# A change to a kernel

A Trainium2 kernel in raw Bass. Each change is traced through the code before it is run; then its result is given, and at the end why.

## The inputs

From the reference program:

~~~python
kernel_name = 'mk_decoder_preln_d1_seqx_r8_2435d9'
~~~

The reference program's inputs, by name, type and shape:

~~~text
x: float32 [1, 1024, 128]
ctx_1024: float32 [1, 6404, 128]
mask_BxSxS2_ik0: int32 [1, 1024, 6404]
L0_attn_W_q: float32 [128, 128]
L0_attn_W_k: float32 [128, 128]
L0_attn_W_v: float32 [128, 128]
L0_attn_W_o: float32 [128, 128]
L0_attn_W_down_kv: float32 [128, 32]
L0_attn_W_up_k: float32 [32, 128]
L0_attn_W_up_v: float32 [32, 128]
L0_xattn_W: float32 [128, 128]
L0_xattn_b: float32 [128]
L0_ffn_w_gate: float32 [352, 128]
L0_ffn_w_up: float32 [352, 128]
L0_ffn_w_down: float32 [128, 352]
~~~

## The kernel

This version passes the check below. Parts that the changes do not touch are left out, as marked.

~~~python
from contextlib import ExitStack
import numpy as np
import concourse.bass as bass
from concourse import mybir
ALU = mybir.AluOpType
ACT = mybir.ActivationFunctionType
AX = mybir.AxisListType
F32 = mybir.dt.float32
BF16 = mybir.dt.bfloat16
I32 = mybir.dt.int32
F32R = mybir.dt.float32r
ONE_ONE = float(np.uint32(0x3F803F80).view(np.float32))
P = 128
BANK = 512
HEADS = 16
# ... lines 16 to 19 left out
PARTS = 3
SHIFT_ROW = 96
MATH_ROWS = 96
FULL_ROWS = SHIFT_ROW + PARTS
HG = 4
VW = 32
def decoder_layer(nc, x, ctx, mask, w_q, w_k, w_v, w_o, w_down_kv, w_up_k, w_up_v,
                  xw, xb, w_gate, w_up, w_down, out):
    S, D = x.shape[1], x.shape[2]
    S2 = ctx.shape[1]
    DL = w_down_kv.shape[1]
    FF = w_gate.shape[0]
    HD = D // HEADS
    NT = S // P
    NG = HEADS // HG
    NH = S // BANK
    TPB = BANK // P
# ... lines 37 to 39 left out
    NC = -(-S2 // BANK)
    MP = 2 * BANK
    NMP = -(-S2 // MP)
    NF = -(-FF // P)
    SCALE = float(D) ** -0.5
    MID_TOKEN = S // 2
# ... lines 46 to 56 stand in the diff
        def sem(name):
# ... lines 58 to 64 stand in the diff
        wuk_sb = sb("wuk_sb", [DL, D]); wuv_sb = sb("wuv_sb", [DL, D])
        xw_sb = sb("xw_sb", [P, D]); xwT = sb("xwT", [P, D]); xb_sb = sb("xb_sb", [P, 1])
        half_neg = sb("half_neg", [P, NT])
        ones_rows = sb("ones_rows", [P, P], BF16)
        wg_raw = sb("wg_raw", [P, 2 * NF, D])
        wd_raw = sb("wd_raw", [P, FF])
        wguT = sb("wguT", [P, 2, FF])
        wdT = sb("wdT", [P, NF, D])
# ... lines 73 to 86 stand in the diff
        qc = sb("qc", [P, 2, P])
        qc_hi = sb("qc_hi", [P, 2, P], F32R); qc_lo = sb("qc_lo", [P, 2, P], F32R)
        xqT = sb("xqT", [P, P]); hT = sb("hT", [P, NF, P])
        f_small = sb("f_small", [P, 2, 32])
        NB = 3
        OPW = HG * S
        with ExitStack() as self_stack:
            def sb1(name, shape, dt=F32):
                return self_stack.enter_context(nc.sbuf_tensor(name, shape, dt))
            ops = [sb1(f"operands_{b}", [P, 4, HG, S], BF16) for b in range(NB)]
            probs = sb1("probs", [P, 2 * HG, BANK])
            oT = sb1("oT", [P, NG * NH, BANK])
            v_ext = sb1("v_ext", [P, NT, HEADS, VW])
            decay = sb1("decay", [P, 2 * S - P])
        OPB = 4 * HG * S // 2
        logits_0 = sb("logits_0", [P, S2])
        pT = sb("pT", [P, 3, BANK]); sb("pad_0", [P, OPB - S2 - 3 * BANK])
        mem = sb("mem", [P, NK, D])
        fa = sb("fa", [P, 4, FF]); sb("pad_1", [P, OPB - NK * D - 4 * FF])
        memT_hi = sb("memT_hi", [P, NK * P], F32R)
        fb = sb("fb", [P, 4, FF]); sb("pad_2", [P, OPB - NK * D - 4 * FF])
        logits_1 = sb("logits_1", [P, S2]); sb("pad_3", [P, 16 * BANK - S2])
        NRING = 4
        mring = sb("mring", [P, NRING, MP], I32)
# ... lines 111 to 117 stand in the diff
        flat = lambda a: a.rearrange("p a b -> p (a b)")
        e_minus, e_plus = flat(probs[:, 0:2, :]), flat(probs[:, 2:4, :])
        scaled = [flat(probs[:, 4:6, :]), flat(probs[:, 6:8, :])]
        qT, kT, kvT, latT = flat(oT[:, 0:2, :]), flat(oT[:, 2:4, :]), flat(oT[:, 4:6, :]), flat(oT[0:DL, 6:8, :])
        parts_sb = ops[1][:, 0:PARTS, :, :].rearrange("p w h n -> p (w h) n").rearrange("p (w a) n -> p w a n", w=4)
        iota_i = ops[2][:, 0, 0:4, :].rearrange("p h n -> p (h n)")[:, 0:2 * (2 * S - P)].bitcast(I32)
        iota_d = ops[2][:, 1, 0:4, :].rearrange("p h n -> p (h n)")[:, 0:2 * (2 * S - P)].bitcast(I32)
        s_x = sem("x_loaded"); s_w = sem("weights_loaded"); s_mem = sem("mem_loaded"); s_fw = sem("ffn_loaded")
        s_ident = sem("ident_ready"); s_iota = sem("iota_ready"); s_iota2 = sem("iota_clamped")
        s_tab = sem("tables_ready"); s_zero = sem("operands_cleared"); s_pool = sem("pool_chain"); s_ones = sem("ones_rows_ready")
        s_var = sem("variance_ready"); s_rstd = sem("rstd_ready"); s_xn = sem("xn_ready")
# ... lines 129 to 135 stand in the diff
        s_mT = sem("maxT_ready"); s_sp = sem("shift_split"); s_sh = [sem("shift_loaded_0"), sem("shift_loaded_1")]
        s_dr = sem("diag_scores_ready"); s_dd = sem("diag_decayed")
        s_st = sem("scoresT_ready"); s_p = sem("probs_ready"); s_pv = sem("pv_block_done"); s_ot = sem("oT_taken")
        s_o1 = sem("o_rows_ready"); s_o2 = sem("attn_rows_ready"); s_o3 = sem("attnT_psum"); s_o4 = sem("attnT_ready")
        s_o5 = sem("wo_ready"); s_o6 = sem("x2_var_ready"); s_o7 = sem("x2_rstd_ready"); s_o8 = sem("x2n_ready")
        s_o9 = sem("x2nT_psum"); s_o10 = sem("x2nT_ready"); s_qb = sem("qc_biased"); s_q1 = sem("qc_psum"); s_q2 = sem("qc_ready")
        s_ql = sem("qc_low_ready"); s_mlo = sem("memT_low_ready"); s_mhi = sem("memT_high_ready"); s_dg = sem("diagT_ready")
        s_mk = [sem(f"mask_loaded_{i}") for i in range(NRING)]
        s_ma = sem("mask_added_ready"); s_mu = sem("mask_used")
        s_lg = sem("logits_ready"); s_lt = sem("logits_taken"); s_nm = sem("neg_max_ready")
        s_e = sem("exp_done"); s_pt = sem("pT_psum"); s_pc = sem("pT_ready"); s_ov = sem("pv_chunk_done")
        s_x3 = sem("x3_ready")
        s_fwq = sem("ffn_weight_quantized"); s_fwt = sem("ffn_weightT_psum"); s_fwc = sem("ffn_weightT_taken")
        s_f1 = sem("x3_var_ready"); s_f2 = sem("x3_rstd_ready"); s_f3 = sem("xq_ready"); s_f4 = sem("xqT_psum")
        s_f5 = sem("xqT_ready"); s_f6 = sem("gate_up_ready"); s_f7 = sem("tanh_ready"); s_f8 = sem("hq_ready")
# ... lines 151 to 164 stand in the diff
        @block.sync
        def _(sp):
            sp.dma_start(x_sb[:, :, :], x[0].rearrange("(t p) d -> p t d", p=P)).then_inc(s_x, 16)
            for dst, src in ((wq_sb, w_q), (wk_sb, w_k), (wv_sb, w_v), (wdn_sb, w_down_kv),
# ... lines 169 to 209 stand in the diff
                    if n == 0:
                        sp.wait_ge(s_pv, NG * BLKS)
                    if n >= NRING:
                        sp.wait_ge(s_mu, n - NRING + 1)
                    w = min(MP, S2 - m * MP)
                    sp.dma_start(mring[:, n % NRING, 0:w],
                                 mask[0, t * P:(t + 1) * P, m * MP:m * MP + w]).then_inc(s_mk[n % NRING], 16)
                if t >= 3:
                    store(sp, t - 3)
            for t in range(NT - 2, NT):
                store(sp, t)
            sp.wait_ge(s_out, 16 * NT)
        @block.gpsimd
        def _(pool):
# ... lines 224 to 233 left out
            pool.iota(iota_i[:, 0:S], pattern=[[1, S]], base=-MID_TOKEN, channel_multiplier=0).then_inc(s_iota, 1)
            pool.wait_ge(s_iota, 1)
            pool.iota(iota_d[:, :], pattern=[[-1, 2 * S - P]], base=S - P, channel_multiplier=1).then_inc(s_iota, 1)
            pool.wait_ge(s_iota, 2)
            pool.wait_ge(s_var, 1)
            pool.tensor_tensor(rstd[:, :], mv[:, :, 1], half_neg[:, :], ALU.pow).then_inc(s_rstd, 1)
            pool.wait_ge(s_rstd, 1)
# ... lines 241 to 254 stand in the diff
            pool.wait_ge(s_prep_ev, 3)
            fixed_rows(2)
            pool.dma_start(wd_raw[:, :], w_down).then_inc(s_fw, 16)
            for i, w in enumerate((w_gate, w_up)):
                full = FF // P
                pool.dma_start(wg_raw[:, i * NF:i * NF + full, :],
                               w[0:full * P].rearrange("(t p) d -> p t d", p=P)).then_inc(s_fw, 16)
                pool.dma_start(wg_raw[0:FF - full * P, i * NF + full, :], w[full * P:FF]).then_inc(s_fw, 16)
            def rstd_of(t, ready, done):
                pool.wait_ge(ready, t + 1)
                pool.tensor_tensor(rstd[:, t:t + 1], mv[:, t, 1:2], half_neg[:, t:t + 1], ALU.pow).then_inc(done, 1)
                pool.wait_ge(done, t + 1)
            for t in range(2):
                rstd_of(t, s_o6, s_o7)
            def mask_piece(n):
                w = min(MP, S2 - (n % NMP) * MP)
                pool.wait_ge(s_mk[n % NRING], 16 * (n // NRING + 1))
                src = mring[:, n % NRING, 0:w]
                pool.tensor_scalar(src.bitcast(F32), src, -1.0, -NEG, ALU.add, ALU.mult).then_inc(s_ma, 1)
                pool.wait_ge(s_ma, n + 1)
            for n in range(NMP + 1 + LEAD // 2):
                mask_piece(n)
            n += 1
            for t in range(NT):
                for m in range(NMP):
                    if m == 2 and t >= 1:
                        rstd_of(t - 1, s_f1, s_f2)
                    if m == 2 and t + 2 < NT:
                        rstd_of(t + 2, s_o6, s_o7)
                    if n < NT * NMP:
                        mask_piece(n)
                        n += 1
            rstd_of(NT - 1, s_f1, s_f2)
        @block.scalar
        def _(act):
            act.wait_ge(s_iota, 1)
            act.activation(e_minus, iota_i[:, 0:S], ACT.Exp, scale=-LAMBDA_DECAY).then_inc(s_tab, 1)
            act.activation(e_plus, iota_i[:, 0:S], ACT.Exp, scale=LAMBDA_DECAY).then_inc(s_tab, 1)
            act.wait_ge(s_iota2, 1)
            act.activation(decay[:, :], decay[:, :], ACT.Exp, scale=2 * LAMBDA_DECAY).then_inc(s_tab, 1)
            def take(n, dst, src, scale=1.0):
                act.wait_ge(s_prep_pe, n)
                act.activation(dst, src, ACT.Copy, scale=scale).then_inc(s_prep_ev, 1)
            two = lambda b: PS[:, b:b + 2, :].rearrange("p a b -> p (a b)")
            take(1, xT[:, :], two(0))
            take(2, qT, two(2), SCALE)
            take(3, kvT, two(4))
            take(4, latT, two(6)[0:DL])
            take(5, kT, two(0))
# ... lines 304 to 306 left out
            for t2 in range(2):
                last = act.activation(v_ext[:, t2 * TPB:(t2 + 1) * TPB, :, 0:HD].rearrange("p t h d -> p (t h) d"),
                                      PS[:, 2 + t2, :].rearrange("p (h d) -> p h d", d=HD), ACT.Copy)
            last.then_inc(s_prep_ev, 1)
            take(7, xwT[:, :], PS[:, 4, 0:P])
            for w0 in (0, 2):
                for w in (w0, w0 + 1):
                    act.wait_ge(s_scaled, w + 1)
                    act.activation(parts_sb[:, w, 0, :], scaled[w % 2], ACT.Copy).then_inc(s_hi, 1)
                for w in (w0, w0 + 1):
                    act.wait_ge(s_rem, w + 1)
                    act.activation(parts_sb[:, w, 1, :], scaled[w % 2], ACT.Copy).then_inc(s_mid, 1)
            act.wait_ge(s_mt, 1)
            act.activation(diagT[:, :], PS[:, 7, 0:P], ACT.Copy).then_inc(s_dg, 1)
            def take_oT(half):
                act.wait_ge(s_pv, NT * (half + 1))
                act.activation(oT[:, half, :], PS[:, 3, :], ACT.Copy).then_inc(s_ot, 1)
            for g in range(NG):
                for b in range(BLKS):
                    gb = g * BLKS + b
                    for h in range(HG):
                        u = gb * HG + h
                        act.wait_ge(s_st, u + 1)
                        if gb >= 2 and h == 0:
                            act.wait_ge(s_pv, gb - 1)
                        act.activation(probs[:, (gb % 2) * HG + h, :], PS[:, u % 3, :], ACT.Exp).then_inc(s_p, 1)
# ... lines 333 to 335 left out
            def attn_step(t, c):
                if c == 1:
                    act.wait_ge(s_o3, t + 1)
                    act.activation(turnT[:, 0, :], PS[:, 6, 0:P], ACT.Copy).then_inc(s_o4, 1)
                if c == 5:
                    act.wait_ge(s_o9, t + 1)
                    act.activation(turnT[:, 1, :], PS[:, 6, 2 * P:3 * P], ACT.Copy).then_inc(s_o10, 1)
                if c == 6:
                    act.wait_ge(s_q1, t + 1)
                    if t >= 2:
                        act.wait_ge(s_lg, NC * (t - 1))
                    act.activation(qc[:, t % 2, :], PS[:, 6, 3 * P:4 * P], ACT.Identity,
                                   bias=xb_sb[:, 0:1]).then_inc(s_qb, 1)
                    act.wait_ge(s_qb, t + 1)
                    act.activation(qc_hi[:, t % 2, :], qc[:, t % 2, :], ACT.Copy).then_inc(s_q2, 1)
# ... lines 351 to 356 left out
            def take_pT(t, c):
                n = t * NC + c
                act.wait_ge(s_pt, n + 1)
                if n >= 3:
                    act.wait_ge(s_ov, n - 2)
                full = [k for k, kw in tiles_of(c) if kw == P]
                o = len(full) * P
                last = act.activation(pT[:, n % 3, 0:o], PS[:, 2 + n % 2, 0:o], ACT.Copy)
                if len(full) < len(tiles_of(c)):
                    last = act.activation(pT[0:KREM, n % 3, o:o + P], PS[0:KREM, 2 + n % 2, o:o + P], ACT.Copy)
                last.then_inc(s_pc, 1)
# ... lines 368 to 378 left out
            def ffn_step(t, c):
# ... lines 380 to 385 left out
                if c == 9:
                    act.wait_ge(s_f9, t + 1)
                    for j in range(NF):
# ... lines 389 to 404 stand in the diff
                        ffn_weight(c)
                    if t >= 1:
                        ffn_step(t - 1, c)
            for c in range(NC):
                ffn_step(NT - 1, c)
        @block.vector
        def _(dve):
# ... lines 412 to 417 left out
            link(dve.memset(v_ext[:, :, :, HD:HD + 1], 1.0))
            def moments(t, src):
                link(dve.bn_stats(stats[:, t, :], src))
# ... lines 421 to 433 left out
            last.then_inc(s_xn, 1)
            dve.wait_ge(s_iota, 2)
            dve.tensor_scalar(decay[:, :], iota_d[:, :], 0.0, None, ALU.min).then_inc(s_iota2, 1)
# ... lines 437 to 448 stand in the diff
                    dve.tensor_tensor(scaled[w % 2], scaled[w % 2], parts_sb[:, w, 0, :], ALU.subtract).then_inc(s_rem, 1)
                for w in (w0, w0 + 1):
# ... lines 451 to 457 stand in the diff
                dve.tensor_tensor_reduce(out=rows, in0=rows,
                                         in1=decay[:, off:off + S], scale=1.0, scalar=-3.0e38,
                                         op0=ALU.mult, op1=ALU.max,
                                         accum_out=row_max[:, mu:mu + 1]).then_inc(s_mxd, 1)
            def mem_parts(c):
                k0, kw = chunk(c)
                src = PS[:, 4 + c % 4, 0:kw]
                dve.wait_ge(s_mt, c + 2)
                if c == 0:
                    dve.wait_ge(s_st, 3 * HG * BLKS)
                dve.tensor_copy(memT_hi[:, k0:k0 + kw], src).then_inc(s_mhi, 1)
                dve.wait_ge(s_mhi, c + 1)
                dve.tensor_tensor(memT_lo[:, k0:k0 + kw], src, memT_hi[:, k0:k0 + kw].bitcast(F32),
                                  ALU.subtract).then_inc(s_mlo, 1)
            def shift_split(g):
                dve.wait_ge(s_mT, g + 1)
                src = PS[0:UNITS, 4, 0:P]
                if g >= 1:
                    dve.wait_ge(s_sh[(g - 1) % 2], 16 * 2 * PARTS * ((g - 1) // 2 + 1))
                link(dve.tensor_scalar(shift_parts[:, 0, :], src, -1.0, None, ALU.mult))
                link(dve.scalar_tensor_tensor(shift_r[:, 0, :], src, -1.0, shift_parts[:, 0, :], ALU.mult, ALU.subtract))
                link(dve.tensor_copy(shift_parts[:, 1, :], shift_r[:, 0, :]))
                dve.tensor_tensor(shift_parts[:, 2, :], shift_r[:, 0, :], shift_parts[:, 1, :], ALU.subtract).then_inc(s_sp, 1)
            dve.wait_ge(s_tab, 3)
            dve.wait_ge(s_dg, 1)
            for mu in range(UNITS):
                max_unit(mu)
            shift_split(0)
            for mu in range(UNITS, UNITS + MAX_LEAD):
                max_unit(mu)
            nd = 0
            for gb in range(NG * BLKS):
                b = gb % BLKS
                for h in range(HG):
# ... lines 492 to 512 stand in the diff
                dve.wait_ge(s_o2, t + 1)
            def attn_step(t, c):
                if c == 2:
                    dve.wait_ge(s_o5, t + 1)
                    link(dve.tensor_tensor(x_sb[:, t, :], x_sb[:, t, :], PS[:, 6, P:2 * P], ALU.add))
                    moments(t, x_sb[:, t, :])
                    dve.tensor_scalar(mv[:, t, 1:2], mv[:, t, 1:2], LN_EPS, None, ALU.add).then_inc(s_o6, 1)
                if c == 4:
                    dve.wait_ge(s_o7, t + 1)
                    dve.tensor_scalar(xn[:, t, :], x_sb[:, t, :], mv[:, t, 0:1], rstd[:, t:t + 1],
                                      ALU.subtract, ALU.mult).then_inc(s_o8, 1)
                if c == 7:
                    dve.wait_ge(s_q2, t + 1)
                    dve.tensor_tensor(qc_lo[:, t % 2, :], qc[:, t % 2, :], qc_hi[:, t % 2, :].bitcast(F32),
                                      ALU.subtract).then_inc(s_ql, 1)
            def masked(n):
                t, c = n // NC, n % NC
# ... lines 530 to 533 left out
                if t >= 2:
                    dve.wait_ge(s_pt, n - 2 * NC + 1)
                elif n == 0:
                    dve.wait_ge(s_st, NG * HG * BLKS)
                elif n == NC:
                    dve.wait_ge(s_o1, NT)
                mk = mring[:, m % NRING, (c % 2) * BANK:(c % 2) * BANK + kw].bitcast(F32)
# ... lines 541 to 549 left out
            def finish_tile(t):
# ... lines 551 to 553 left out
                dve.wait_ge(s_ov, NC * (t + 1))
# ... lines 555 to 575 left out
            def ffn_weight(n):
                if n == 0:
                    dve.wait_ge(s_fw, 80)
                if n < 2 * NF:
                    rows = min(P, FF - (n % NF) * P)
                    quantize(wg_raw[0:rows, n, :], wg_raw[0:rows, n, :], rows, D // BLOCK, s_fwq)
# ... lines 582 to 584 left out
            def ffn_step(t, c):
# ... lines 586 to 604 left out
                    quantize(fb[:, 2, :], fb[:, 1, :], P, FF // BLOCK, s_f8, (0,))
                if c == 8:
                    quantize(fb[:, 2, :], fb[:, 1, :], P, FF // BLOCK, s_f8, (1,))
# ... lines 608 to 617 stand in the diff
                    if t == 0 and c < 2 * NF + 1:
                        ffn_weight(c)
                    if c == 0 and t >= 1:
                        finish_tile(t - 1)
                    if t + 2 < NT:
                        attn_step(t + 2, c)
                    if t >= 1:
                        ffn_step(t - 1, c)
                    n = (t + 1) * NC + LEAD + c
                    if n < NT * NC:
                        masked(n)
            finish_tile(NT - 1)
            for c in range(NC):
                ffn_step(NT - 1, c)
        @block.tensor
        def _(pe):
            def mm(o, a, b, start=True, stop=True):
                return pe.matmul(o, a, b, start=start, stop=stop)
            pe.wait_ge(s_ident, 1)
            pe.wait_ge(s_xn, 1)
            for t in range(NT):
                last = pe.transpose(PS[:, t // TPB, (t % TPB) * P:(t % TPB + 1) * P], xn[:, t, :], ident[:, :])
            last.then_inc(s_prep_pe, 1)
            pe.wait_ge(s_w, 16 * 9)
            pe.wait_ge(s_prep_ev, 1)
            for i in range(NH):
                last = mm(PS[:, 2 + i, :], wq_sb[:, :], xT[:, i * BANK:(i + 1) * BANK])
            last.then_inc(s_prep_pe, 1)
            for i in range(NH):
                mm(PS[:, 4 + i, :], wk_sb[:, :], xT[:, i * BANK:(i + 1) * BANK], stop=False)
                last = mm(PS[:, 4 + i, :], wv_sb[:, :], xT[:, i * BANK:(i + 1) * BANK], start=False)
            last.then_inc(s_prep_pe, 1)
            pe.wait_ge(s_prep_ev, 3)
            for i in range(NH):
                last = mm(PS[0:DL, 6 + i, :], wdn_sb[:, :], kvT[:, i * BANK:(i + 1) * BANK])
            last.then_inc(s_prep_pe, 1)
            pe.wait_ge(s_prep_ev, 4)
            for i in range(NH):
                last = mm(PS[:, i, :], wuk_sb[:, :], latT[:, i * BANK:(i + 1) * BANK])
            last.then_inc(s_prep_pe, 1)
            for t in range(NT):
                last = mm(PS[:, 2 + t // TPB, (t % TPB) * P:(t % TPB + 1) * P], latT[:, t * P:(t + 1) * P], wuv_sb[:, :])
            last.then_inc(s_prep_pe, 1)
            pe.transpose(PS[:, 4, 0:P], xw_sb[:, :], ident[:, :]).then_inc(s_prep_pe, 1)
            pe.wait_ge(s_tab, 3)
# ... lines 663 to 678 stand in the diff
                pe.wait_ge(s_mxd, UNITS * (g + 1))
                pe.transpose(PS[0:UNITS, 4, 0:P], row_max[:, g * UNITS:(g + 1) * UNITS], ident[:, :]).then_inc(s_mT, 1)
# ... lines 681 to 722 stand in the diff
                    pe.wait_ge(s_mem, 32)
                if c >= 4:
                    pe.wait_ge(s_mlo, c - 3)
                for k, kw in tiles_of(c):
                    j = k % TPB
                    last = pe.transpose(PS[:, 4 + c % 4, j * P:j * P + kw], mem[0:kw, k, :], ident[0:kw, 0:kw])
                last.then_inc(s_mt, 1)
            pe.wait_ge(s_ones, 1)
            pe.wait_ge(s_prep_ev, 7)
            pe.wait_ge(s_dg, 1)
            for mu in range(UNITS):
                max_unit(mu)
            max_rows(0)
            for mu in range(UNITS, UNITS + MAX_LEAD):
                max_unit(mu)
            for gb in range(NG * BLKS):
# ... lines 739 to 776 stand in the diff
                if c == 2:
                    pe.wait_ge(s_o4, t + 1)
                    mm(PS[:, 6, P:2 * P], turnT[:, 0, :], wo_sb[:, :]).then_inc(s_o5, 1)
                if c == 5:
                    pe.wait_ge(s_o8, t + 1)
                    pe.transpose(PS[:, 6, 2 * P:3 * P], xn[:, t, :], ident[:, :]).then_inc(s_o9, 1)
                if c == 6:
                    pe.wait_ge(s_o10, t + 1)
                    mm(PS[:, 6, 3 * P:4 * P], xwT[:, :], turnT[:, 1, :]).then_inc(s_q1, 1)
            def logits(n):
                t, c = n // NC, n % NC
# ... lines 788 to 792 left out
                bank = PS[:, n % 2, 0:kw]
                qh, ql = qc_hi[:, t % 2, :], qc_lo[:, t % 2, :]
                mh, ml = memT_hi[:, k0:k0 + kw], memT_lo[:, k0:k0 + kw]
                mm(bank, qh, mh, stop=False)
                mm(bank, qh, ml, start=False, stop=False)
                mm(bank, ql, mh, start=False).then_inc(s_lg, 1)
            def probs_T(t, c):
                n = t * NC + c
                if n >= 2:
                    pe.wait_ge(s_pc, n - 1)
                pe.wait_ge(s_e, t * NE + c * BANK // EXP_W + 1)
# ... lines 804 to 818 left out
            def ffn_weight(n):
# ... lines 820 to 822 left out
                if n < 2 * NF:
                    rows = min(P, FF - (n % NF) * P)
# ... lines 825 to 830 left out
            def ffn_step(t, c):
# ... lines 832 to 838 left out
                if c == 4:
                    pe.wait_ge(s_f5, t + 1)
                    mm(PS[:, 7, 0:FF], xqT[:, :], wguT[:, 0, :]).then_inc(s_f6, 1)
                if c == 6:
                    pe.wait_ge(s_fg, t + 1)
                    mm(PS[:, 7, 0:FF], xqT[:, :], wguT[:, 1, :]).then_inc(s_f6, 1)
# ... lines 845 to 850 left out
                if c == 10:
                    pe.wait_ge(s_f10, t + 1)
                    for j in range(NF):
# ... lines 854 to 863 stand in the diff
                    probs_T(t, c)
                    n = (t + 1) * NC + LEAD + c
                    if n < NT * NC:
                        logits(n)
                    if t * NC + c > 0:
                        pv_chunk(t * NC + c - 1)
                    if t + 2 < NT:
                        attn_step(t + 2, c)
                    if t == 0 and c < 2 * NF + 1:
                        ffn_weight(c)
                    if t >= 1:
                        ffn_step(t - 1, c)
            pv_chunk(NT * NC - 1)
            for c in range(NC):
# ... lines 878 to 881 left out
def kernel(**inputs):
# ... lines 883 to 886 left out
    for name in _INS:
        a = np.ascontiguousarray(inputs[name])
        arrays[f"in_{name}"] = a
        args.append(nc.dram_tensor(f"in_{name}", a.shape, mybir.dt.from_np(a.dtype), kind="ExternalInput").ap())
    shape = inputs["x"].shape
    out = nc.dram_tensor("out_0", shape, F32, kind="ExternalOutput").ap()
# ... lines 893 to 895 left out
~~~

## The check

Each version is built for the chip and then run in the instruction-level simulator with its race detector on. The run must end, and the outputs must be finite and agree with the reference within bounds. A version can fail by a data race, a semaphore race, a deadlock, NaN or inf, wrong values, a read of memory that it has not written, or a refusal by the build. The simulator fills memory that was never written with NaN and refuses most reads of bytes that still belong to an earlier tile.

## Change 1, to the kernel above

~~~diff
--- before.py
+++ after.py
@@ -46,11 +46,11 @@
     ROUNDER = 1.5 * 2.0 ** 22
     TIE_DOWN = 1.0 - 2.0 ** -22
     assert D == P and HD == 8 and KREM > 0
-    UNITS = NT * HG
+    UNITS = HG * TPB
     BLKS = NH * NT
     MAX_LEAD = 6
     MEM_BLOCK = NG * BLKS - NC
-    LEAD = 3
+    LEAD = 7
     with ExitStack() as stack:
         def sb(name, shape, dt=F32):
             return stack.enter_context(nc.sbuf_tensor(name, shape, dt))
@@ -58,7 +58,8 @@
             return stack.enter_context(nc.semaphore(name))
         PS = stack.enter_context(nc.psum_tensor("banks", [P, 8, BANK], F32))
         SLOTS = 2 * PARTS - 1
-        scratch = nc.dram_tensor("split_scratch", [4, HEADS, SLOTS, HD, S], BF16, kind="Internal").ap()
+        k_scratch = nc.dram_tensor("key_parts", [2, HEADS, SLOTS, HD, S], BF16, kind="Internal").ap()
+        q_scratch = nc.dram_tensor("query_parts", [2, PARTS, HD, NH, HEADS, BANK], BF16, kind="Internal").ap()
         ident = sb("ident", [P, P])
         wq_sb = sb("wq_sb", [P, D]); wk_sb = sb("wk_sb", [P, D]); wv_sb = sb("wv_sb", [P, D])
         wo_sb = sb("wo_sb", [P, D]); wdn_sb = sb("wdn_sb", [P, DL])
@@ -73,14 +74,14 @@
         x_sb = sb("x_sb", [P, NT, D])
         xn = sb("xn", [P, NT, D])
         stats = sb("stats", [P, NT, 6]); mv = sb("mv", [P, NT, 2]); rstd = sb("rstd", [P, NT])
-        row_max = sb("row_max", [P, NG * UNITS])
+        row_max = sb("row_max", [P, NG * NH * UNITS])
         shift_r = sb("shift_r", [UNITS, 1, P])
         shift_parts = sb("shift_parts", [UNITS, PARTS, P], BF16)
         diagT = sb("diagT", [P, P])
         head_rcp = sb("head_rcp", [P, HEADS])
         turnT = sb("turnT", [P, 2, P])
         cmax = sb("cmax", [P, 2, NC]); neg_max = sb("neg_max", [P, NT])
-        EXP_W = 4 * BANK
+        EXP_W = 2 * BANK
         NE = -(-S2 // EXP_W)
         esum = sb("esum", [P, NT, NE]); rden = sb("rden", [P, NT])
         memT_lo = sb("memT_lo", [P, NK * P], F32R)
@@ -111,7 +112,10 @@
         assert NRING * MP == NT * HEADS * VW
         def operand(buf, which):
             return ops[buf][:, which, :, :]
-        QL, QU, KL, KU = range(4)
+        QL, KL, QU, KU = range(4)
+        def queries(buf, which, half):
+            return ops[buf][:, which, :, :].rearrange("p h n -> p (h n)").rearrange(
+                "p (a h n) -> p a h n", a=NH, h=HG)[:, half, :, :]
         def logits_sb(t):
             return (logits_0, logits_1)[t % 2]
         xT = ops[2][:, 2, 0:2, :].rearrange("p h n -> p (h n)").bitcast(F32)
@@ -129,7 +133,7 @@
         s_prep_pe = sem("prep_psum_ready"); s_prep_ev = sem("prep_psum_taken")
         s_scaled = sem("scaled_ready"); s_hi = sem("hi_ready"); s_rem = sem("remainder_ready")
         s_mid = sem("mid_ready"); s_lo = sem("lo_ready"); s_scr = [sem(f"scratch_written_{w}") for w in range(4)]
-        s_op = [sem(f"operands_loaded_{b}") for b in range(NB)]
+        s_op = [[sem(f"lower_operands_loaded_{b}") for b in range(NB)], [sem(f"upper_operands_loaded_{b}") for b in range(NB)]]
         s_mt = sem("memT_psum_ready"); s_mtc = sem("memT_psum_taken")
         dch = sem("vector_chain")
         s_mx = sem("max_scores_ready"); s_mxd = sem("max_scores_taken")
@@ -151,14 +155,15 @@
         s_f9 = sem("hqT_psum"); s_f10 = sem("hqT_ready"); s_f11 = sem("y_psum"); s_f12 = sem("y_ready"); s_fg = sem("gated_ready"); s_fh = sem("hidden_ready")
         s_out = sem("out_written")
         block = stack.enter_context(nc.Block())
+        def key_tile(b):
+            return b % NT // 2 + (b % 2) * TPB
         def is_diag(b):
-            return (b % NT) // TPB == b // NT
-        def units_of(b):
-            return [(b % NT, b // NT, h) for h in range(HG)]
+            return key_tile(b) // TPB == b // NT
         def chunk(c):
             return c * BANK, min(BANK, S2 - c * BANK)
         def tiles_of(c):
             return [(k, min(P, S2 - k * P)) for k in range(c * TPB, min((c + 1) * TPB, NK))]
+        ROW_BANKS = (4, 5, 7)
         def store(sp, t):
             sp.wait_ge(s_f12, t + 1)
             sp.dma_start(out[0, t * P:(t + 1) * P, :], x_sb[:, t, :]).then_inc(s_out, 16)
@@ -169,41 +174,63 @@
                              (wuk_sb, w_up_k), (wuv_sb, w_up_v), (wo_sb, w_o), (xw_sb, xw)):
                 sp.dma_start(dst[:, :], src).then_inc(s_w, 16)
             sp.dma_start(xb_sb[:, :], xb.rearrange("(p a) -> p a", a=1)).then_inc(s_w, 16)
-            for w in range(4):
+            def store_parts(w):
                 sp.wait_ge(s_lo, w + 1)
-                for slot in range(PARTS if w in (QL, QU) else SLOTS):
-                    sp.dma_start(scratch[w, :, slot], parts_sb[:, w, slot % PARTS, :]).then_inc(s_scr[w], 16)
-            def load_operands(g):
-                for w in range(4):
-                    if g == 0:
-                        sp.wait_ge(s_scr[w], 16 * (PARTS if w in (QL, QU) else SLOTS))
-                    o = operand(g % NB, w)
-                    for s in range(PARTS):
-                        slot = 0 if w in (QL, QU) else s
-                        r = s * PARTS * HD
-                        sp.dma_start(o[r:r + PARTS * HD, :, :],
-                                     scratch[w, g * HG:(g + 1) * HG, slot:slot + PARTS].rearrange("h a d n -> (a d) h n")
-                                     ).then_inc(s_op[g % NB], 16)
-            def load_shift(g):
-                sp.wait_ge(s_sp, g + 1)
+                if w in (KL, KU):
+                    for slot in range(SLOTS):
+                        sp.dma_start(k_scratch[w // 2, :, slot], parts_sb[:, w, slot % PARTS, :]).then_inc(s_scr[w], 16)
+                    return
+                for part in range(PARTS):
+                    for half in range(NH):
+                        sp.dma_start(q_scratch[w // 2, part, :, half].rearrange("d h n -> h d n"),
+                                     parts_sb[:, w, part, half * BANK:(half + 1) * BANK]).then_inc(s_scr[w], 16)
+            def load_operand(g, w):
+                if g == 0:
+                    sp.wait_ge(s_scr[w], 16 * (PARTS * NH if w in (QL, QU) else SLOTS))
+                for s in range(PARTS):
+                    rows = operand(g % NB, w)[s * PARTS * HD:(s + 1) * PARTS * HD, :, :]
+                    if w in (KL, KU):
+                        src = k_scratch[w // 2, g * HG:(g + 1) * HG, s:s + PARTS].rearrange("h a d n -> (a d) h n")
+                    else:
+                        rows = rows.rearrange("p h n -> p (h n)").rearrange("p (a m) -> p a m", a=NH)
+                        src = q_scratch[w // 2, :, :, :, g * HG:(g + 1) * HG].rearrange("a d f h n -> (a d) f (h n)")
+                    sp.dma_start(rows, src).then_inc(s_op[w // 2][g % NB], 16)
+            def load_shift(hg):
+                g, half = hg // NH, hg % NH
+                sp.wait_ge(s_sp, hg + 1)
                 for w in (QL, QU):
                     for i in range(PARTS):
-                        sp.dma_start(operand(g % NB, w)[SHIFT_ROW + i:SHIFT_ROW + i + 1, :, :].rearrange(
-                            "p h (t q) -> p (h t) q", q=P), shift_parts[:, i, :]).then_inc(s_sh[g % 2], 16)
+                        row = queries(g % NB, w, half)[SHIFT_ROW + i:SHIFT_ROW + i + 1, :, :]
+                        sp.dma_start(row.rearrange("p h (t q) -> p (h t) q", q=P),
+                                     shift_parts[:, i, :]).then_inc(s_sh[hg % 2], 16)
+            store_parts(QL)
+            store_parts(KL)
             sp.wait_ge(s_zero, 1)
-            load_operands(0)
-            for g in range(1, NB):
-                sp.wait_ge(s_zero, g + 1)
-                load_operands(g)
+            load_operand(0, QL)
+            load_operand(0, KL)
+            store_parts(QU)
+            store_parts(KU)
+            load_operand(0, QU)
+            load_operand(0, KU)
             load_shift(0)
+            sp.wait_ge(s_zero, 2)
+            for w in range(4):
+                load_operand(1, w)
             load_shift(1)
+            sp.wait_ge(s_zero, 3)
+            for w in range(4):
+                load_operand(2, w)
+            load_shift(2)
             sp.wait_ge(s_st, 1 * HG * BLKS)
-            load_operands(3)
-            load_shift(2)
+            for w in range(4):
+                load_operand(3, w)
+            load_shift(3)
+            load_shift(4)
             sp.wait_ge(s_st, 2 * HG * BLKS)
             sp.dma_start(mem[:, 0:NKF, :], ctx[0, 0:NKF * P].rearrange("(t p) d -> p t d", p=P)).then_inc(s_mem, 16)
             sp.dma_start(mem[0:KREM, NKF, :], ctx[0, NKF * P:S2]).then_inc(s_mem, 16)
-            load_shift(3)
+            for hg in range(5, NG * NH):
+                load_shift(hg)
             for t in range(NT + 1):
                 for m in range(NMP if t < NT else 0):
                     n = t * NMP + m
@@ -241,14 +268,15 @@
             def fixed_rows(b):
                 words = ops[b][:, :, :, :].rearrange("p w h n -> p (w h n)").bitcast(F32)
                 link(pool.memset(words[64:SHIFT_ROW, :], 0.0))
-                pool.memset(words[SHIFT_ROW:FULL_ROWS, KL * OPW // 2:], ONE_ONE).then_inc(s_zero, 1)
+                pool.memset(words[SHIFT_ROW:FULL_ROWS, :].rearrange("p (a w n) -> p a w n", a=2, w=2)[:, :, 1, :],
+                            ONE_ONE).then_inc(s_zero, 1)
                 pool.wait_ge(s_zero, b + 1)
             fixed_rows(0)
             link(pool.memset(ones_rows[:, :], 0.0))
             pool.memset(ones_rows[SHIFT_ROW:FULL_ROWS, :], 1.0).then_inc(s_ones, 1)
             pool.wait_ge(s_ones, 1)
             for w in range(4):
-                pool.wait_ge(s_scr[w], 16 * (PARTS if w in (QL, QU) else SLOTS))
+                pool.wait_ge(s_scr[w], 16 * (PARTS * NH if w in (QL, QU) else SLOTS))
             fixed_rows(1)
             pool.wait_ge(s_iota2, 1)
             pool.wait_ge(s_tab, 2)
@@ -389,16 +417,17 @@
                         w = min(P, FF - j * P)
                         last = act.activation(hT[0:w, j, :], PS[0:w, 7, j * P:(j + 1) * P], ACT.Copy)
                     last.then_inc(s_f10, 1)
-            for t in range(2):
-                for c in range(NC):
-                    attn_step(t, c)
+            for c in range(NC):
+                attn_step(0, c)
+            for c in range(NC):
+                attn_step(1, c)
             for e in range(NE):
                 exp_piece(0, e)
             for t in range(NT):
                 for c in range(NC):
+                    take_pT(t, c)
                     if c >= NC - NE and t + 1 < NT:
                         exp_piece(t + 1, c - (NC - NE))
-                    take_pT(t, c)
                     if t + 2 < NT:
                         attn_step(t + 2, c)
                     if t == 0 and c < 2 * NF + 1:
@@ -437,12 +466,12 @@
             dve.wait_ge(s_prep_ev, 2)
             dve.wait_ge(s_tab, 2)
             for w0 in (0, 2):
-                if w0 == 2:
-                    dve.wait_ge(s_prep_ev, 5)
                 for w in (w0, w0 + 1):
-                    src, e = ((qT, e_minus), (qT, e_plus), (kT, e_plus), (kT, e_minus))[w]
+                    src, e = ((qT, e_minus), (kT, e_plus), (qT, e_plus), (kT, e_minus))[w]
                     if w0 == 2:
                         dve.wait_ge(s_lo, w - 1)
+                    if w == 1:
+                        dve.wait_ge(s_prep_ev, 5)
                     dve.tensor_tensor(scaled[w % 2], src, e, ALU.mult).then_inc(s_scaled, 1)
                 for w in (w0, w0 + 1):
                     dve.wait_ge(s_hi, w + 1)
@@ -451,7 +480,7 @@
                     dve.wait_ge(s_mid, w + 1)
                     dve.tensor_tensor(parts_sb[:, w, 2, :], scaled[w % 2], parts_sb[:, w, 1, :], ALU.subtract).then_inc(s_lo, 1)
             def max_unit(mu):
-                qt = mu % NT
+                qt = (mu // UNITS) % NH * TPB + mu % TPB
                 dve.wait_ge(s_mx, mu + 1)
                 off = S - P - qt * P
                 rows = PS[:, 4 + 2 * (mu % 2):6 + 2 * (mu % 2), :].rearrange("p a b -> p (a b)")
@@ -492,21 +521,21 @@
                     if is_diag(b):
                         nd += 1
                         dve.wait_ge(s_dr, nd)
-                        u, c0 = gb * HG + h, (b % TPB) * P
+                        u, c0 = gb * HG + h, (key_tile(b) % TPB) * P
                         dve.tensor_tensor(PS[:, u % 3, c0:c0 + P], PS[:, u % 3, c0:c0 + P], diagT[:, :],
                                           ALU.mult).then_inc(s_dd, 1)
                     mu = UNITS + MAX_LEAD + 2 * gb
-                    if h == 1 and mu % UNITS == 0 and mu <= NG * UNITS:
+                    if h == 1 and mu % UNITS == 0 and mu <= NG * NH * UNITS:
                         shift_split(mu // UNITS - 1)
-                    if h == 2 and mu < NG * UNITS:
+                    if h == 2 and mu < NG * NH * UNITS:
                         max_unit(mu)
-                    if h == 3 and mu + 1 < NG * UNITS:
+                    if h == 3 and mu + 1 < NG * NH * UNITS:
                         max_unit(mu + 1)
                     if h == 3 and 0 <= gb - MEM_BLOCK < NC:
                         mem_parts(gb - MEM_BLOCK)
-            for t in range(NT):
+            def attn_rows(t):
                 dve.wait_ge(s_o1, t + 1)
-                rows = PS[:, 4 + t % 4, :].rearrange("p (h v) -> p h v", v=VW)
+                rows = PS[:, ROW_BANKS[t % 3], :].rearrange("p (h v) -> p h v", v=VW)
                 link(dve.reciprocal(head_rcp[:, :], rows[:, :, HD]))
                 dve.tensor_tensor(xn[:, t, :].rearrange("p (h d) -> p h d", d=HD), rows[:, :, 0:HD],
                                   head_rcp[:, :].unsqueeze(2).broadcast_to([P, HEADS, HD]), ALU.mult).then_inc(s_o2, 1)
@@ -608,10 +637,14 @@
                 if c == 11:
                     dve.wait_ge(s_f11, t + 1)
                     dve.tensor_tensor(x_sb[:, t, :], x_sb[:, t, :], PS[:, 7, 0:D], ALU.add).then_inc(s_f12, 1)
-            for t in range(2):
-                for c in range(NC):
-                    attn_step(t, c)
+            attn_rows(0)
+            for c in range(NC):
+                if 0 < c < NT:
+                    attn_rows(c)
+                attn_step(0, c)
             for n in range(NC + LEAD):
+                if n < NC:
+                    attn_step(1, n)
                 masked(n)
             for t in range(NT):
                 for c in range(NC):
@@ -663,16 +696,19 @@
             pe.wait_ge(s_prep_ev, 4)
             pe.transpose(PS[:, 7, 0:P], decay[:, S - P:S], ident[:, :]).then_inc(s_mt, 1)
             def max_unit(mu):
-                g, h, qt = mu // UNITS, (mu % UNITS) // NT, mu % NT
+                hg, h = mu // UNITS, mu % UNITS // TPB
+                g, qt = hg // NH, hg % NH * TPB + mu % TPB
                 if mu >= 2:
                     pe.wait_ge(s_mxd, mu - 1)
                 if mu % UNITS == 0:
-                    pe.wait_ge(s_op[g % NB], 16 * 4 * PARTS * (g // NB + 1))
-                    if g >= 1:
-                        pe.wait_ge(s_sp, g)
-                ql, kl = operand(g % NB, QL), operand(g % NB, KL)
+                    if hg % NH == 0:
+                        pe.wait_ge(s_op[0][g % NB], 16 * 2 * PARTS * (g // NB + 1))
+                    if hg >= 1:
+                        pe.wait_ge(s_sp, hg)
+                ql, kl = queries(g % NB, QL, hg % NH), operand(g % NB, KL)
+                j = mu % TPB
                 for i in range(NH):
-                    last = mm(PS[:, 4 + 2 * (mu % 2) + i, :], ql[0:MATH_ROWS, h, qt * P:(qt + 1) * P],
+                    last = mm(PS[:, 4 + 2 * (mu % 2) + i, :], ql[0:MATH_ROWS, h, j * P:(j + 1) * P],
                               kl[0:MATH_ROWS, h, i * BANK:(i + 1) * BANK])
                 last.then_inc(s_mx, 1)
             def max_rows(g):
@@ -681,42 +717,43 @@
             nd = [0]
             def scores(u):
                 g, b, h = u // (BLKS * HG), (u // HG) % BLKS, u % HG
-                kt, half = b % NT, b // NT
+                kt, half = key_tile(b), b // NT
                 if u >= 3:
                     pe.wait_ge(s_p, u - 2)
                 bank = PS[:, u % 3, :]
                 ks = slice(kt * P, (kt + 1) * P)
-                q0, d0 = half * BANK, (kt - half * TPB) * P
-                ql, kl, qu, ku = (operand(g % NB, w)[:, h, :] for w in (QL, KL, QU, KU))
+                d0 = (kt - half * TPB) * P
+                kl, ku = (operand(g % NB, w)[:, h, :] for w in (KL, KU))
+                ql, qu = (queries(g % NB, w, half)[:, h, :] for w in (QL, QU))
                 if not is_diag(b):
                     q, k = (ql, kl) if kt < half * TPB else (qu, ku)
-                    mm(bank, k[0:FULL_ROWS, ks], q[0:FULL_ROWS, q0:q0 + BANK]).then_inc(s_st, 1)
+                    mm(bank, k[0:FULL_ROWS, ks], q[0:FULL_ROWS, :]).then_inc(s_st, 1)
                     return
                 if d0 > 0:
-                    mm(bank[:, 0:d0], ku[0:FULL_ROWS, ks], qu[0:FULL_ROWS, q0:q0 + d0])
+                    mm(bank[:, 0:d0], ku[0:FULL_ROWS, ks], qu[0:FULL_ROWS, 0:d0])
                 if d0 + P < BANK:
-                    mm(bank[:, d0 + P:BANK], kl[0:FULL_ROWS, ks], ql[0:FULL_ROWS, q0 + d0 + P:q0 + BANK])
-                mm(bank[:, d0:d0 + P], kl[0:MATH_ROWS, ks], ql[0:MATH_ROWS, q0 + d0:q0 + d0 + P]).then_inc(s_dr, 1)
+                    mm(bank[:, d0 + P:BANK], kl[0:FULL_ROWS, ks], ql[0:FULL_ROWS, d0 + P:BANK])
+                mm(bank[:, d0:d0 + P], kl[0:MATH_ROWS, ks], ql[0:MATH_ROWS, d0:d0 + P]).then_inc(s_dr, 1)
             def shift_diag(u):
                 g, b, h = u // (BLKS * HG), (u // HG) % BLKS, u % HG
                 if not is_diag(b):
                     return
-                kt, half = b % NT, b // NT
-                q0, d0 = half * BANK, (kt - half * TPB) * P
+                kt, half = key_tile(b), b // NT
+                d0 = (kt - half * TPB) * P
                 nd[0] += 1
                 pe.wait_ge(s_dd, nd[0])
                 pe.matmul(PS[:, u % 3, d0:d0 + P], ones_rows[0:FULL_ROWS, :],
-                          operand(g % NB, QL)[0:FULL_ROWS, h, q0 + d0:q0 + d0 + P],
+                          queries(g % NB, QL, half)[0:FULL_ROWS, h, d0:d0 + P],
                           start=False, stop=True, skip_group_check=True).then_inc(s_st, 1)
             def pv(gb):
                 g, b = gb // BLKS, gb % BLKS
-                kt = b % NT
+                kt = key_tile(b)
                 pe.wait_ge(s_p, HG * (gb + 1))
-                if kt == 0 and gb > 0:
+                if b % NT == 0 and gb > 0:
                     pe.wait_ge(s_ot, gb // NT)
                 for h in range(HG):
                     last = pe.matmul(PS[h * VW:(h + 1) * VW, 3, :], v_ext[:, kt, g * HG + h, :],
-                                     probs[:, (gb % 2) * HG + h, :], start=(kt == 0), stop=(kt == NT - 1))
+                                     probs[:, (gb % 2) * HG + h, :], start=(b % NT == 0), stop=(b % NT == NT - 1))
                 last.then_inc(s_pv, 1)
             def mem_tiles(c):
                 if c == 0:
@@ -739,38 +776,42 @@
                 g, b = gb // BLKS, gb % BLKS
                 u, mu = gb * HG, UNITS + MAX_LEAD + 2 * gb
                 if b == 0:
-                    pe.wait_ge(s_sh[g % 2], 16 * 2 * PARTS * (g // 2 + 1))
+                    pe.wait_ge(s_op[1][g % NB], 16 * 2 * PARTS * (g // NB + 1))
+                if b % NT == 0:
+                    hg = gb // NT
+                    pe.wait_ge(s_sh[hg % 2], 16 * 2 * PARTS * (hg // 2 + 1))
                 scores(u)
                 scores(u + 1)
-                if mu % UNITS == 0 and mu <= NG * UNITS:
+                if mu % UNITS == 0 and mu <= NG * NH * UNITS:
                     max_rows(mu // UNITS - 1)
                 shift_diag(u)
                 scores(u + 2)
-                if mu < NG * UNITS:
+                if mu < NG * NH * UNITS:
                     max_unit(mu)
                 shift_diag(u + 1)
                 if gb > 0:
                     pv(gb - 1)
                 scores(u + 3)
                 shift_diag(u + 2)
-                if mu + 1 < NG * UNITS:
+                if mu + 1 < NG * NH * UNITS:
                     max_unit(mu + 1)
                 if 0 <= gb - MEM_BLOCK < NC:
                     mem_tiles(gb - MEM_BLOCK)
                 shift_diag(u + 3)
             pv(NG * BLKS - 1)
-            pe.wait_ge(s_ot, NG * NH)
-            pe.wait_ge(s_mlo, NC)
-            for t in range(NT):
-                if t >= 4:
-                    pe.wait_ge(s_o2, t - 3)
+            def attn_rows(t):
+                if t == 0:
+                    pe.wait_ge(s_ot, NG * NH)
+                    pe.wait_ge(s_mlo, NC)
+                if t >= 3:
+                    pe.wait_ge(s_o2, t - 2)
                 for g in range(NG):
-                    last = pe.transpose(PS[:, 4 + t % 4, g * P:(g + 1) * P],
+                    last = pe.transpose(PS[:, ROW_BANKS[t % 3], g * P:(g + 1) * P],
                                         oT[:, g * NH + t // TPB, (t % TPB) * P:(t % TPB + 1) * P], ident[:, :])
                 last.then_inc(s_o1, 1)
             def attn_step(t, c):
                 if c == 1:
-                    pe.wait_ge(s_o2, NT)
+                    pe.wait_ge(s_o2, t + 1)
                     if t >= 1:
                         pe.wait_ge(s_q2, t)
                     pe.transpose(PS[:, 6, 0:P], xn[:, t, :], ident[:, :]).then_inc(s_o3, 1)
@@ -854,10 +895,14 @@
                         w = min(P, FF - j * P)
                         last = mm(PS[:, 7, 0:D], hT[0:w, j, :], wdT[0:w, j, :], start=(j == 0), stop=(j == NF - 1))
                     last.then_inc(s_f11, 1)
-            for t in range(2):
-                for c in range(NC):
-                    attn_step(t, c)
+            attn_rows(0)
+            for c in range(NC):
+                if 0 < c < NT:
+                    attn_rows(c)
+                attn_step(0, c)
             for n in range(NC + LEAD):
+                if n < NC:
+                    attn_step(1, n)
                 logits(n)
             for t in range(NT):
                 for c in range(NC):
~~~

### Trace

**Step 1. Inventory, in diff order.**
- Constants: `UNITS` goes from NT*HG to HG*TPB, `LEAD` from 3 to 7. `MAX_LEAD = 6` and `MEM_BLOCK = NG * BLKS - NC` stay.
- `scratch` is split into `k_scratch` and `q_scratch`.
- `row_max` is sized by NG * NH * UNITS and `EXP_W` halves.
- Operand order becomes QL, KL, QU, KU, with a `queries` view.
- `s_op` becomes two lists.
- `key_tile` interleaves key tiles; `ROW_BANKS` is new.
- SP: stores and loads are reordered, with eight `load_shift` calls.
- Pool: the ones rows and the `s_scr` counts change.
- ACT: `take_pT` now precedes `exp_piece`.
- DVE: the prep order, `max_unit`, the guards, `attn_rows` and the lead-in loop change.
- PE: the matching parts change, on banks 0-2, 3 and 4-7.

**Step 2. Sizes.** `two(b)` spans two banks for S columns, and `oT` has NG*NH slots, used as 0:8. HEADS=16 and HG=4 give NG=4. So NH=2, S=1024, NT=8, TPB=4, BLKS=16 and NG*BLKS=64. `UNITS` falls from 32 to 16. There are 128 max units in total before and after (4*32, 4*2*16). NC is not printed as a number, but `if c == 11:` in `ffn_step` increments `s_f12`, and each `store` waits on it, so NC is at least 12.

**Step 3. Query scratch.** The store writes `q_scratch[w // 2, part, :, half]` in h,d,n order from partitions h*8+d. The load reads "(a d) f (h n)" as [24, 2, 2048] into a [24, 2, 2048] view, the layout that `queries` slices. Stores per query: PARTS*NH = 6, so 96, which is what SP and Pool wait for. Keys keep 5 slots, so 80. `w // 2` maps QL,KL to 0 and QU,KU to 1. Consistent.

**Step 4. Are the ones rows on the keys?** `"p (a w n) -> p a w n"` with a=2, w=2 and index w=1 selects operands 1 and 3, which are KL and KU. The query rows 96-98 come from `load_shift`. In that row, index h*4+t equals mu % 16, as `h = mu % UNITS // TPB` and `mu % TPB` give. Closed.

**Step 5. DVE prep order.** `((qT, e_minus), (kT, e_plus), (qT, e_plus), (kT, e_minus))` matches the renumbering. kT is read first at w=1, and `if w == 1: dve.wait_ge(s_prep_ev, 5)` precedes it. Closed by that line.

**Step 6. Can SP and PE deadlock over shifts?** In the block loop mu = 22+2gb. `max_rows(1)` comes at mu=32, gb=5; the later ones at gb = 13, 21, 29, 37, 45, 53. Half-group hg is consumed at gb=8*hg: hg=1 is ready at 5 and used at 8; hg=4 is ready at 29 and used at 32; hg=7 is ready at 53 and used at 56. SP's `s_st` 64 comes after gb=15, before `load_shift(3)`, whose row maxima come at gb=21; `s_st` 128 comes after gb=31, before `load_shift(5)` at 37. Group 2 operands are issued after `load_shift(1)` at gb=5 and needed at gb=21. Group 3 operands are issued after gb=15 and needed at gb=37. No cycle. `shift_split(hg)` waits for load hg-1, which protects `shift_parts`.

**Step 7. Operand counts.** Each half of a group's operands posts 2*3*16=96; PE waits `16 * 2 * PARTS * (g // NB + 1)`: 96, and 192 for g=3. g=3 is issued only after `s_st` 64, when g=0 has been consumed. Closed.

**Step 8. Interleaved keys.** `key_tile` runs 0,4,1,5,2,6,3,7. Half 0 has diagonals at b=0,2,4,6 and half 1 at 9,11,13,15. PE and DVE both count `nd` through `is_diag`. `pv` starts and stops on `b % NT`, so accumulation in bank 3 covers all eight tiles. This hunk is clean.

**Step 9. Do the last max units now run into the memory transposes?** With the old UNITS=32, mu=38+2gb: units ended at gb=44 and the last `max_rows` came at gb=45. Now mu=22+2gb: unit 126 and unit 127 are at gb=52, and `max_rows(7)` is at mu=128, gb=53. `MEM_BLOCK` is 64-NC, at most 52. With NC=12, `mem_tiles(0)` runs at gb=52, in bank 4 (`4 + c % 4`).

**Step 10. Bank 4 at gb=52 (NC=12), PE side.** `max_unit(126)` writes banks 4 and 5. `max_unit(127)` waits `s_mxd >= 126`, so only units 0..125 have been taken. Then `mem_tiles(0)` waits `s_mem` 32, and `if c >= 4: pe.wait_ge(s_mlo, c - 3)` does not apply at c=0. It transposes into bank 4. The reader is DVE's unit 126, whose `tensor_tensor_reduce` covers banks 4 and 5 and increments `s_mxd` to 127.

Could a diagonal wait order it? Here b=4 and kt=2, a diagonal block. `shift_diag(u + 2)` waits for DVE's h=2 multiply, but DVE does that multiply before `max_unit(126)`. `shift_diag(u + 3)` comes after `mem_tiles`. `scores(u + 3)` and `pv(51)` wait on ACT's `s_p`, whose increments also precede unit 126 in no way that depends on it. Nothing orders the PE write after the DVE read. The Trainium skill's PSUM page says a TensorE write and a VectorE access of the same bank and quadrant at once is a collision.

**Step 11. The following block.** At gb=53 `max_rows(7)` waits `s_mxd` 128 and writes `PS[0:UNITS, 4, 0:P]`. DVE's order at gb=52, h=3 is multiply, `max_unit(127)`, then `mem_parts(0)`, which reads bank 4 after its `s_mt` wait. The count of 128 is posted before `mem_parts(0)`, and PE has no `s_mlo` wait there. So the transposed maxima can overwrite memory columns still to be copied: a second unordered pair, with wrong data if it lands early.

**Step 12. A larger NC.** With NC=13, `mem_tiles(0)` is at gb=51 beside units 124 and 125. It follows unit 125's wait for `s_mxd >= 124`, so unit 124 in banks 4-5 is again unprotected; then `max_unit(126)` overwrites bank 4 after only `s_mxd >= 125`, while `mem_parts(0)` follows `max_unit(125)` on DVE. Every admissible NC leaves an unordered pair.

**Step 13. The remainder.** `attn_rows` cycles banks 4, 5, 7 with `s_o2 >= t - 2` before reuse, and bank 6 serves `attn_step`. For NC=12, NMP=6, lead-in chunk 18 needs mask piece 9; Pool prepares NMP+1+3=10 pieces, 0..9. `attn_step(1, n)` precedes chunk NC, which needs query tile 1. The `exp_piece` body is left out, so its changed count cannot be checked.

**Step 14. Ranking.** The slower drain of max units (per block they start 16 earlier in mu) with `MEM_BLOCK` unchanged puts memory transposes into bank 4 while DVE still reads scores there. The missing order holds on every schedule, and no wait cycle was found ahead of it. Wrong values would be a consequence. The forecast is a data race in PSUM bank 4.

Verdict before the run: it fails with a data race (chance of passing: 5 in 100).

### Result

The version failed with a data race.

~~~text
PsumBankConflict: PSUM bank conflict (core 0): DVE READ(banks) and the earlier PE WRITE(banks) both use PSUM bank 4, partitions 0-31, and nothing orders them: the earlier instruction is PE instruction #963 and engine DVE is only synchronized with PE instructions through #952.
Prior Instruction I-5280 :  PE Matmult out=[dt.float32@banks_set+2432:[[4096, 128], [1, 128]]] in=[dt.float32@ident_set:[[128, 128], [1, 128]], dt.float32@mem_set+384:[[6528, 128], [1, 128]]] start_tensor_calc=True stop_tensor_calc=True is_transpose=True tile_size=(128, 128) tile_position=(0, 0)  update:S[memT_psum_ready]++1
Current Instruction I-2383 : DVE TENSOR_TENSOR_REDUCE_MULT_MAX wait:S[max_scores_ready]>=125 out=[dt.float32@banks_set+2048:[[4096, 128], [1, 1024]], dt.float32@row_max_set+124:[[128, 128], [1, 1]]] in=[dt.float32@banks_set+2048:[[4096, 128], [1, 1024]], dt.float32@decay_set+384:[[1920, 128], [1, 1024]], -300000000000000000000000000000000000000, 1] isa_opcode=174 verify=True op_name=TENSOR_TENSOR_REDUCE_MULT_MAX rd1_en=True subdim=0 shape=CustomDveShape.TTSS imm2=0.0 row=1 perf_max=0 stateful=False 
~~~

## Trying a fix

Step 12 found it: NK = 6528/128 = 51, so NC = 13; unit 124 reads bank 4 against PE #963, `mem_tiles(0)`, k=3. Repair finishes units first. `LEAD` and interleaved `attn_step(1, n)` also create printed wait cycles on Pool and PE, mended alongside.

~~~diff
--- before.py
+++ after.py
@@ -49,5 +49,5 @@
     UNITS = HG * TPB
     BLKS = NH * NT
-    MAX_LEAD = 6
+    MAX_LEAD = 10
     MEM_BLOCK = NG * BLKS - NC
     LEAD = 7
@@ -293,6 +293,5 @@
                 pool.tensor_tensor(rstd[:, t:t + 1], mv[:, t, 1:2], half_neg[:, t:t + 1], ALU.pow).then_inc(done, 1)
                 pool.wait_ge(done, t + 1)
-            for t in range(2):
-                rstd_of(t, s_o6, s_o7)
+            rstd_of(0, s_o6, s_o7)
             def mask_piece(n):
                 w = min(MP, S2 - (n % NMP) * MP)
@@ -303,4 +302,6 @@
             for n in range(NMP + 1 + LEAD // 2):
                 mask_piece(n)
+                if n == 0:
+                    rstd_of(1, s_o6, s_o7)
             n += 1
             for t in range(NT):
@@ -551,5 +552,5 @@
                     dve.tensor_scalar(xn[:, t, :], x_sb[:, t, :], mv[:, t, 0:1], rstd[:, t:t + 1],
                                       ALU.subtract, ALU.mult).then_inc(s_o8, 1)
-                if c == 7:
+                if c == 6:
                     dve.wait_ge(s_q2, t + 1)
                     dve.tensor_tensor(qc_lo[:, t % 2, :], qc[:, t % 2, :], qc_hi[:, t % 2, :].bitcast(F32),
@@ -759,4 +760,5 @@
                 if c == 0:
                     pe.wait_ge(s_mem, 32)
+                    pe.wait_ge(s_sp, NG * NH)
                 if c >= 4:
                     pe.wait_ge(s_mlo, c - 3)
@@ -908,4 +910,6 @@
                 for c in range(NC):
                     probs_T(t, c)
+                    if t + 2 < NT:
+                        attn_step(t + 2, c)
                     n = (t + 1) * NC + LEAD + c
                     if n < NT * NC:
@@ -913,6 +917,4 @@
                     if t * NC + c > 0:
                         pv_chunk(t * NC + c - 1)
-                    if t + 2 < NT:
-                        attn_step(t + 2, c)
                     if t == 0 and c < 2 * NF + 1:
                         ffn_weight(c)
~~~

Units now end at gb=50; `max_rows(7)` and the `s_sp` wait precede `mem_tiles(0)` at gb=51. Pool prepares mask piece 0 before awaiting `s_o6` 2, which DVE posts after `masked(1)`. `logits` reaches tile t+2 at c=6, so PE's `attn_step` moves ahead and DVE's low query part moves to c=6. The left-out waits of `masked` and `logits` are likely as assumed; a hidden ordering dependency is the remaining risk. Chance of passing: 77 in 100.

The patched version passed the check.

The pass confirms that the bank 4 fault is cured, by units that finish earlier and a wait on `s_sp`; it was not run on a chip. It gives up PE's issue of `logits` and `pv_chunk` ahead of `attn_step`. "printed wait cycles" is false: the waits of `masked` and `logits` that would close them are left out, so these were guesses. No run tested the Pool, `c == 6` or PE reordering hunks alone.

## Why change 1 failed

The deciding rule comes from the message and from the Trainium skill's PSUM page: a TensorE write beside a VectorE read of one bank and quadrant raises `PSUM_COLLISION`. A chip is exposed to this, and an early transpose would also replace the scores being read (not run). Before the change, the last unit ran at gb=44 and `max_rows(3)` waited for `s_mxd` 128 at gb=45, six blocks before the transposes.

The trace in hindsight. Step 12 decided it for NC=13; step 10 made the same argument for NC=12, a count that the message rules out.

Step 12 is false in "overwrites bank 4 after only `s_mxd >= 125`". Block 52 is diagonal, so `shift_diag(u)` first waits for `s_dd` 105, and DVE queues that multiply behind `mem_parts(0)`.

Step 11's second pair needs NC=12. In the patched version `max_rows(7)` and `mem_tiles(0)` share block 51, which is not diagonal, so the wait for `s_sp` 8 is what keeps the transposes behind `shift_split(7)`.

Step 13's figures also assumed NC=12. With 13, NMP is 7, and chunk 19 needs piece 10 of pieces 0 to 10. The `exp_piece` doubt rests on left-out lines. Step 14's finding of no wait cycle ahead of the race is borne out, since the run reached the race; no run of this version tested what lies behind it.

Step 14 is false in "slower drain": both versions issue two units per block. Only the first count of the block loop fell, from 38 to 22, so the units end eight blocks later.

To carry over. When a change to loop constants shifts one user of a PSUM bank later, recompute the block where that user ends and compare it with the block where the next user starts. Check that the next user's first access to each shared bank and quadrant is ordered after the earlier user's last one.
